# A change to a kernel

A Trainium2 kernel in Tile. Each change is traced through the code before it is run; then its result is given, and at the end why.

## The inputs

From the reference program:

~~~python
kernel_name = 'mk_conv_attn_hybrid_d2_conv_nchw256_1e4387'
~~~

The reference program's inputs, by name, type and shape:

~~~text
x: float32 [4, 256, 64, 64]
L0_conv_w_off: float32 [27, 256, 3, 3]
L0_conv_b_off: float32 [27]
L0_conv_w_conv: float32 [256, 256, 3, 3]
L1_attn_gamma: float32 [256]
L1_attn_beta: float32 [256]
L1_attn_Wq: float32 [256, 256]
L1_attn_Wk: float32 [256, 256]
L1_attn_Wv: float32 [256, 256]
L1_attn_Wg: float32 [256, 256]
L1_attn_bg: float32 [256]
L1_attn_Wo: float32 [256, 256]
L1_attn_bo: float32 [256]
L1_ffn_router_w: float32 [8, 256]
L1_ffn_w1: float32 [8, 256, 256]
L1_ffn_b1: float32 [8, 256]
L1_ffn_w2: float32 [8, 256, 256]
L1_ffn_b2: float32 [8, 256]
~~~

## The kernel

This version passes the check below. Parts that the changes do not touch are left out, as marked.

~~~python
import math
from contextlib import ExitStack
import concourse.bass as bass
import concourse.tile as tile
from concourse import mybir
from concourse.masks import make_identity
from concourse._compat import with_exitstack
F32 = mybir.dt.float32
I32 = mybir.dt.int32
AF = mybir.ActivationFunctionType
ALU = mybir.AluOpType
AX = mybir.AxisListType
PSUM = bass.MemoryType.PSUM
DRAM = bass.MemoryType.DRAM
P = 128
B, C, H, W = 4, 256, 64, 64
HW = H * W
NCH = C // P
K2 = 9
# ... lines 20 to 26 stand in the diff
CR = C + NX
BLK = 512
NT = BLK // P
RB = BLK // W
STEPS = NR * K2
NGB = 10
AHEAD = NGB + 1
LEAD, LAG = 4, 1
TAP = LAG + NT
OUT = 6
EARLIEST = 12
FIRST = 32
# ... lines 39 to 45 left out
NBLK = HW // BLK
# ... lines 47 to 54 left out
TOK = B * max(SIZES) * BLK
TB = 256
NTB = TB // P
CAP = TOK + TB
UNITS = [2 * B * n * BLK // P for n in SIZES]
# ... lines 60 to 65 left out
STATE = BLK * C // P
# ... lines 67 to 78 left out
ATT_SCALE = 1.0 / math.sqrt(DHEAD) / math.sqrt(HW)
# ... lines 80 to 102 left out
):
    nc = tc.nc
    V, S, T, G = nc.vector, nc.scalar, nc.tensor, nc.gpsimd
    const = ctx.enter_context(tc.tile_pool(name="const", bufs=1))
    dram = ctx.enter_context(tc.tile_pool(name="dram", bufs=1, space=DRAM))
    ident = const.tile([P, P], F32, name="ident")
    make_identity(nc, ident)
    ones = const.tile([P, P], F32, name="ones")
    G.memset(ones, 1.0)
    nhalf = const.tile([P, 8], F32, name="nhalf")
    G.memset(nhalf, -0.5)
    def block_diagonal(pool, name, size, value):
        m = pool.tile([P, P], F32, name=name)
        mv = m.rearrange("p (g s) -> p g s", s=size)
        G.memset(m, value)
        G.affine_select(
            out=mv, in_=mv, compare_op=ALU.is_ge, fill=0.0, base=0,
            pattern=[[-size, P // size], [0, size]], channel_multiplier=1,
        )
        G.affine_select(
            out=mv, in_=mv, compare_op=ALU.is_ge, fill=0.0, base=size - 1,
            pattern=[[size, P // size], [0, size]], channel_multiplier=-1,
# ... lines 125 to 135 left out
    def load_router(pool, name):
        t = pool.tile([P, NCH, NX], F32, name=name)
        G.memset(t[:, :, NE:], -1.0 / C)
        nc.sync.dma_start(t[:, :, :NE], router_w.rearrange("(ch p) o -> p ch o", p=P))
        return t
    def routed(rows, to, rw, ps_turned, ps_out, pool, name):
        pr, wTs = [], {}
        def turned(n):
            tp = ps_turned.tile([P, C], F32, name=f"{name}_tp{n}", tag="tp")
            for ch in range(NCH):
                T.transpose(tp[:, ch * P : (ch + 1) * P], rows[n][:, ch * P : (ch + 1) * P], ident)
            wTs[n] = pool.tile([P, C], F32, name=f"{name}_wT{n}", tag="sT")
            (V.tensor_copy if n % 2 else S.copy)(wTs[n], tp)
        def product(n):
            if not n:
                pr.append(ps_out.tile([P, len(rows), NX], F32, name=f"{name}_pr", tag="om"))
            for ch in range(NCH):
                T.matmul(
# ... lines 154 to 156 left out
        for n in range(len(rows) + 1):
            if n < len(rows):
# ... lines 159 to 162 left out
        V.tensor_copy(to, pr[0].rearrange("p (ch k) n -> p ch k n", ch=NCH))
# ... lines 164 to 173 left out
    def rstd_of(pool, var, n, name, twice=False):
        ve = pool.tile([P, n], F32, name=f"{name}_ve", tag=f"ve{n}")
        if twice:
            V.tensor_scalar(ve, var, 1.0 + EPS, EPS * EPS, ALU.mult, ALU.add)
# ... lines 178 to 180 left out
        issued.append(G.tensor_tensor(r, ve, nhalf[:, :n], ALU.pow))
        return r
    def layernorm(pool, dst, src, name, twice=False):
# ... lines 184 to 189 left out
        for i in range(NT):
            V.tensor_scalar(
                dst[:, i, :], src[:, i, :], mv[:, i, 0:1], r[:, i : i + 1],
                ALU.subtract, ALU.mult,
# ... lines 194 to 212 left out
    def squared(pool, spare, t, name):
        var = spare.tile([P, NT], F32, name=f"{name}_var", tag="e_var")
        for i in range(NT):
            junk = spare.tile([P, C], F32, name=f"{name}_sq{i}", tag="e_sq", bufs=1)
            S.activation(
# ... lines 218 to 222 left out
        V.tensor_scalar(ve, var, (1.0 + EPS) / C, EPS * EPS, ALU.mult, ALU.add)
        yield
        r = pool.tile([P, NT], F32, name=f"{name}_rstd", tag=f"rstd{NT}")
        issued.append(G.tensor_tensor(r, ve, nhalf[:, :NT], ALU.pow))
        yield
        nb = pool.tile([P, NT], F32, name=f"nb{name}", tag="nb")
        V.tensor_tensor(nb, t[:, :, CR - 1], r, ALU.mult)
        norms[name] = nb, r
        yield
    def offset(pool, name):
        mv, r = norms[name]
        nb = pool.tile([P, NT], F32, name=f"nb{name}", tag="nb")
        V.scalar_tensor_tensor(nb, mv[:, :, 0], -1.0, r, ALU.mult, ALU.mult)
        norms[name] = nb, r
    def normal(t, name, i):
        nb, r = norms[name]
        S.activation(
            t[:, i, :], t[:, i, :], AF.Identity, bias=nb[:, i : i + 1], scale=r[:, i : i + 1]
        )
    def turned_half(psum_pool, tag, t, ch, name):
        tp = psum_pool.tile([P, BLK], F32, name=f"tpb{name}_{ch}", tag=tag)
        for i in range(NT):
            T.transpose(tp[:, i * P : (i + 1) * P], t[:, i, ch * P : (ch + 1) * P], ident)
        return tp
    def scaled_half(tp, b, j, ch):
        S.activation(
            channel_major(b, j)[:, ch, :], tp, AF.Identity,
            scale=vectors[0][:, ch : ch + 1], bias=vectors[1][:, ch : ch + 1],
        )
    def products(b, j, ch):
        pending.extend(
            (j, s_, t_, ch)
            for o in range(b + 1) for s_, t_ in dict.fromkeys(((o, b), (b, o)))
        )
    def multiply(pool, parts, most):
        for _ in range(min(most, len(pending))):
            j, s_, t_, ch = pending.pop(0)
            junk = pool.tile([P, BLK], F32, name=f"junk{s_}{t_}{ch}_{j}", tag="junk")
            V.scalar_tensor_tensor(
# ... lines 262 to 268 stand in the diff
    ]
    with ExitStack() as actx:
        aw = actx.enter_context(tc.tile_pool(name="a_w", bufs=1))
        ag = actx.enter_context(tc.tile_pool(name="a_gather", bufs=1))
        asm = actx.enter_context(tc.tile_pool(name="a_sm", bufs=5))
        ast = actx.enter_context(tc.tile_pool(name="a_stage", bufs=1))
        made = actx.enter_context(ExitStack())
        ap_ = actx.enter_context(tc.tile_pool(name="a_params", bufs=2))
        azt = made.enter_context(tc.tile_pool(name="a_zt", bufs=2, side="right"))
        apad = made.enter_context(tc.tile_pool(name="a_pad", bufs=2, side="right"))
        atmp = made.enter_context(tc.tile_pool(name="a_tmp", bufs=1, side="right"))
        axs = [
            made.enter_context(tc.tile_pool(name="a_x0", bufs=1, side="right")),
            actx.enter_context(tc.tile_pool(name="a_x1", bufs=1)),
        ]
        ps_tp = actx.enter_context(tc.tile_pool(name="ps_tp", bufs=3, space=PSUM))
        ps_sum = actx.enter_context(tc.tile_pool(name="ps_sum", bufs=1, space=PSUM))
        ps_om = actx.enter_context(tc.tile_pool(name="ps_om", bufs=2, space=PSUM))
        ps_acc = actx.enter_context(tc.tile_pool(name="ps_acc", bufs=2, space=PSUM))
# ... lines 288 to 294 stand in the diff
            return nc.sync.dma_start(
                xraw[b][:, ch, cols],
                x[b, ch * P : (ch + 1) * P].rearrange("p h w -> p (h w)")[:, cols],
            )
        image_tile(0)
        for n in range(2 * NCH):
            load_piece(0, n)
        woff_sb = aw.tile([P, NCH, 3, 3, QUAD], F32, name="woff_sb")
        V.memset(woff_sb, 0.0)
        for ch in range(NCH):
            nc.sync.dma_start(
                woff_sb[:, ch, :, :, :NOFF],
# ... lines 307 to 310 left out
        nc.sync.dma_start(boff_sb[QUAD : QUAD + NOFF], b_off.unsqueeze(1))
        tap_sum = aw.tile([3 * QUAD, NOFF], F32, name="tap_sum")
        for kj in range(3):
            ps = slice(kj * QUAD, (kj + 1) * QUAD)
            V.tensor_copy(tap_sum[ps], ident[ps, kj * QUAD : kj * QUAD + NOFF])
        ocs = [aw.tile([3 * QUAD, RB, W], F32, name=f"oc{n}") for n in range(3)]
        for oc in ocs:
            V.memset(oc, 0.0)
        wconv_sb = aw.tile([P, NCH, K2, C], F32, name="wconv_sb")
        for ch in range(NCH):
            nc.sync.dma_start(wconv_sb[:, ch], w_conv[ch * P : (ch + 1) * P])
        rwc_sb = load_router(aw, "rwc_sb")
# ... lines 323 to 340 stand in the diff
            ps = slice(half * 64, half * 64 + 64)
            G.iota(
                gi[ps, 0], pattern=[[2, NR], [1, 3], [0, 3]], base=half - 1, channel_multiplier=0
            )
            G.iota(gi[ps, 1], pattern=[[0, NR], [0, 3], [1, 3]], base=-1, channel_multiplier=1)
        V.tensor_copy(grid, gi)
        params, stores = {}, {}
        def pieces(b):
            first, later = [], []
            xr = xraw[b]
            st = asm.tile([P, NCH, NBLK, V.BN_STATS_DIM], F32, name=f"gst{b}", tag="gst", bufs=1)
            mv = asm.tile([P, NCH, V.BN_AGGR_DIM], F32, name=f"gmv{b}", tag="gmv", bufs=2)
            gm = asm.tile([P, NCH], F32, name=f"gm{b}", tag="gm", bufs=2)
            dv = asm.tile([P, NCH], F32, name=f"dv{b}", tag="dv", bufs=2)
            nb = asm.tile([P, NCH], F32, name=f"nb{b}", tag="nb", bufs=2)
            ve = asm.tile([P, NCH], F32, name=f"ve{b}", tag="gve", bufs=2)
            rs = asm.tile([P, NCH], F32, name=f"rs{b}", tag="grs", bufs=2)
            pm = []
            def stats(ch, j):
                V.bn_stats(st[:, ch, j, :], xr[:, ch, j * BLK : (j + 1) * BLK])
                if j == NBLK - 1:
                    V.bn_aggr(mv[:, ch, :], st[:, ch].rearrange("p j s -> p (j s)"))
            def group_of(src):
                pm.append(ps_om.tile([P, NCH], F32, name=f"pm{b}_{len(pm)}", tag="om"))
                T.matmul(pm[-1], group_mean, src, start=True, stop=True)
            def deviations():
                V.tensor_copy(gm, pm[0])
                V.tensor_tensor(dv, mv[:, :, 0], gm, ALU.subtract)
                V.tensor_tensor(dv, dv, dv, ALU.mult)
                V.tensor_tensor(dv, dv, mv[:, :, 1], ALU.add)
            def shift():
                V.scalar_tensor_tensor(nb, gm, -1.0, rs, ALU.mult, ALU.mult)
            n = FIRST
            out_ = later if b else first
            for ch in range(NCH):
                for j in range(NBLK):
                    at = LOADS[2 * ch + 2 * j // NBLK] + LANDED + j % (NBLK // 2)
                    out_.append((at if b else n, lambda ch=ch, j=j: stats(ch, j)))
                    n += 1
            out_.append((n + 1, lambda: group_of(mv[:, :, 0])))
            out_.append((n + 2, deviations))
            out_.append((n + 3, lambda: group_of(dv)))
            out_.append((n + 4, lambda: V.tensor_scalar(ve, pm[1], EPS, None, ALU.add)))
            out_.append(
                (n + 5, lambda: G.tensor_tensor(rs, ve, nhalf[:, :NCH], ALU.pow))
            )
# ... lines 387 to 394 stand in the diff
                lo, hi = max(y0, 0), min(y0 + RB + 2, H)
                if not offsets:
                    lo, hi = y0 + 1, y0 + RB + 1
                t = {}
                between = "" if table else "_"
                def norm(ch):
                    if ch == 0:
                        t["xs"] = apad.tile(
                            [P, NCH, RB + 2, W], F32, name=f"xs{b}_{q}{between}",
                            tag="xs" if table or alone else "xs_",
                            bufs=2 if table or alone else 1,
                        )
                        if offsets and lo > y0:
                            G.memset(t["xs"][:, :, 0, :], 0.0)
                        if offsets and hi < y0 + RB + 2:
                            G.memset(t["xs"][:, :, RB + 1, :], 0.0)
                    to, of = t["xs"][:, ch, lo - y0 : hi - y0], xrv[:, ch, lo:hi]
                    scale, bias = rs[:, ch : ch + 1], nb[:, ch : ch + 1]
                    if alone:
                        V.tensor_scalar(to, of, scale, bias, ALU.mult, ALU.add)
                    else:
                        S.activation(to, of, AF.Identity, bias=bias, scale=scale)
                def turn(i):
                    xc = t["xs"][:, :, 1 : RB + 1].rearrange("p ch y x -> p ch (y x)")
                    t["tp"] = ps_tp.tile([P, C], F32, name=f"tpx{b}_{q}_{i}", tag="tp")
                    for ch in range(NCH):
                        T.transpose(
                            t["tp"][:, ch * P : (ch + 1) * P], xc[:, ch, i * P : (i + 1) * P],
                            ident,
# ... lines 424 to 435 stand in the diff
                        for two in range(2):
                            yy = q * RB + yl + 1 - two
                            stores[b] = nc.sync.dma_start(
                                tv[yy : yy + RB - 1 : 2, 1 : W + 1, two, :].rearrange(
                                    "t x c -> x t c"
                                ),
                                zt[yl * W : (yl + 1) * W],
                            )
                def rows_of(n):
                    if n == 0:
                        t["po"] = ps_om.tile([3 * QUAD, RB, W], F32, name=f"po{b}_{q}", tag="om")
                    ch, ki = divmod(n, 3)
                    T.matmul(
                        t["po"], woff_sb[:, ch, ki].rearrange("p kj o -> p (kj o)"),
                        t["xs"][:, ch, ki : ki + RB],
                        start=(n == 0), stop=(n == NCH * 3 - 1),
                    )
                oc = ocs[q % 2 if table else 2]
                def shifted(kj):
                    ps = slice(kj * QUAD, (kj + 1) * QUAD)
                    to = slice(max(0, 1 - kj), W - max(0, kj - 1))
                    of = slice(max(0, kj - 1), W - max(0, 1 - kj))
                    S.activation(
                        oc[ps, :, to], t["po"][ps, :, of], AF.Identity, bias=boff_sb[ps]
                    )
                def summed(half):
# ... lines 462 to 464 left out
                    for i in range(half * 2, half * 2 + 2):
                        T.matmul(
                            t["pt"][:, i, :], ocf[:, i * P : (i + 1) * P], tap_sum,
                            start=True, stop=True,
                        )
                def kept():
                    if b and not q:
                        oms.append(atmp.tile([P, NR, NOFF], F32, name=f"om{b}", tag="om"))
                    of[q] = oms[0][:, rows_in(q), :] if b else atmp.tile(
                        [P, NT, NOFF], F32, name=f"om{b}_{q}", tag="om_", bufs=2
                    )
# ... lines 476 to 486 stand in the diff
                if offsets:
                    for m in range(NCH * 3):
                        out_.append((at + 4 + 2 * m + m // 2, lambda m=m: rows_of(m)))
                    for kj in range(3):
                        out_.append((at + 18 + kj, lambda kj=kj: shifted(kj)))
                    out_.append((at + 22, lambda: summed(0)))
                    out_.append((at + 23, lambda: summed(1)))
                    out_.append((at + 24, kept))
                return out_
            of = {}
            def rows_in(q):
                return slice(q * NT, (q + 1) * NT)
            def positions(rows, given, at, each):
                name = f"{b}_{rows.start}"
                nr = rows.stop - rows.start
# ... lines 502 to 506 left out
                def masked():
                    S.activation(
# ... lines 509 to 511 left out
                def placed():
                    V.tensor_tensor(
                        tmp("pos", "pos"),
                        given()[:, :, : 2 * K2].rearrange("p r (k two) -> p two r k", two=2),
                        grid[:, :, rows], ALU.add,
                    )
                def indexed():
                    p0 = t["p0"]
                    V.tensor_scalar(
                        p0[:, 0], p0[:, 0], float(TW), float(TW + 1), ALU.mult, ALU.add
                    )
                    V.tensor_tensor(params[b][0][:, rows], p0[:, 0], p0[:, 1], ALU.add)
                def weighted(corner):
                    wy, wx = (("hi", "lo")[corner % 2], ("hi", "lo")[corner // 2])
                    V.tensor_tensor(
                        params[b][1][:, corner, rows], t[wy][:, 0], t[wx][:, 1], ALU.mult
                    )
                def both(key):
                    V.tensor_tensor(t[key][:, 0], t[key][:, 0], t["mask"], ALU.mult)
                def clamp():
                    V.tensor_scalar(t["pos"], t["pos"], -1.0, float(H), ALU.max, ALU.min)
# ... lines 533 to 536 left out
                def other():
                    V.tensor_scalar(tmp("hi", "pos"), t["lo"], -1.0, 1.0, ALU.mult, ALU.add)
# ... lines 539 to 564 left out
            if b:
                for q in range(NBLK):
                    block(q, n + q * PERIOD)
                n += (NBLK - 1) * PERIOD + 25
                later.append((FIRST_HALF - 1, place_for))
                later.append((BORDERS, lambda: borders_behind(stores[b])))
                half = NR // 2
                second = (n, 2) if b == B - 1 else (STEPS + SECOND_HALF, 1)
                for rows, at, each in (
                    (slice(0, half), FIRST_HALF, 1), (slice(half, NR), *second)
                ):
                    later.extend(
                        positions(rows, lambda rows=rows: oms[0][:, rows], at, each)
                    )
# ... lines 579 to 587 stand in the diff
                first.extend(positions(rows_in(q), lambda q=q: of[q], at + 25, 4))
            for q in range(EARLY, NBLK):
                at = (q - 2) * NT * K2 + 12
                block(q, at, table=False)
                assert at + 24 < OWN[q] and OWN[q] + 6 <= q * NT * K2 - AHEAD, q
                later.extend(positions(rows_in(q), lambda q=q: of[q], OWN[q], 3))
            order = {nc.vector.engine, nc.scalar.engine, nc.tensor.engine}
            with tc.manual_schedule(engines=order):
                emit(first)
            return later
        def emit(todo):
            for _, fn in sorted(todo, key=lambda p: p[0]):
                fn()
        gs = [ag.tile([P, 4 * C], F32, name=f"g{i}") for i in range(NGB)]
# ... lines 602 to 608 left out
        def gather(n):
            b, r, k = split(n)
            g = G.indirect_dma_start(
                out=gs[n % NGB], out_offset=None, in_=tables[b],
# ... lines 613 to 617 left out
            tc.declare_no_dep(g.ins, group=buffer, reason="ordered by the last corner")
# ... lines 619 to 621 left out
        def again(n):
            tc.add_manual_dep(
                gather(n + NGB).ins, last_corner[n].ins.name,
                mybir.DependencyInfo(mybir.DependencyClass.Sync, mybir.DependencyReason.DATA),
                reason="the last corner read from the buffer",
            )
        def corner0(n):
            b, r, k = split(n)
            ss[n] = asm.tile([P, C], F32, name=f"s{n}", tag="s", bufs=LEAD + 2)
            first = S.activation(
                ss[n], gs[n % NGB][:, :C], AF.Copy, scale=params[b][1][:, 0, r, k : k + 1]
            )
            tc.add_to_no_dep_group(f"buffer {n % NGB}", first.ins)
        def corner(n, c):
            if 0 <= n < B * STEPS:
                b, r, k = split(n)
                kept = partial[:, n % 2, :]
                last_corner[n] = V.scalar_tensor_tensor(
                    kept if c == 1 else ss[n], gs[n % NGB][:, c * C : (c + 1) * C],
                    params[b][1][:, c, r, k : k + 1], kept if c == 2 else ss[n], ALU.mult, ALU.add,
# ... lines 642 to 646 left out
        def turned(n):
            s = ss.pop(n)
            tps[n] = ps_tp.tile([P, C], F32, name=f"tps{n}", tag="tp")
            for ch in range(NCH):
                T.transpose(
                    tps[n][:, ch * P : (ch + 1) * P], s[:, ch * P : (ch + 1) * P], ident
                )
        def to_sbuf(n):
            tap, i = divmod(n, NT)
            if i == 0:
                sTs[tap] = asm.tile([P, NCH, BLK], F32, name=f"sT{tap}", tag="sT", bufs=2)
            S.copy(
# ... lines 659 to 661 left out
        def product(n):
            tap, part = divmod(n, NT)
            block, k = divmod(tap, K2)
            oh, ch = divmod(part, NCH)
            if k == 0 and ch == 0:
                accs[block, oh] = ps_acc.tile([P, BLK], F32, name=f"acc{block}_{oh}", tag="acc")
            T.matmul(
                accs[block, oh], wconv_sb[:, ch, k, oh * P : (oh + 1) * P], sTs[tap][:, ch, :],
# ... lines 670 to 673 left out
        def residual(block, oh):
            b, j = divmod(block, NBLK)
            if oh == 0:
                sums[block] = ast.tile([P, NCH, BLK], F32, name=f"sum{block}", tag="sum")
            V.tensor_tensor(
                sums[block][:, oh, :], accs.pop((block, oh)),
                xraw[b][:, oh, j * BLK : (j + 1) * BLK], ALU.add,
            )
        def by_token(block, i):
            backs[i] = ps_tp.tile([P, CR], F32, name=f"back{block}_{i}", tag="tp")
            for ch in range(NCH):
                T.matmul(
                    backs[i][:, ch * P : (ch + 1) * P],
                    sums[block][:, ch, i * P : (i + 1) * P], ident,
                    start=(ch == 0), stop=False, is_transpose=True,
                )
            for ch in range(NCH):
                T.matmul(
                    backs[i][:, C:CR], sums[block][:, ch, i * P : (i + 1) * P],
                    rwc_sb[:, ch, :], start=False, stop=(ch == NCH - 1),
                )
        def done(block, i):
            b, j = divmod(block, NBLK)
            if i == 0:
                outs[b] = ast.tile([P, NT, CR], F32, name=f"o{b}_{j}", tag="o")
            S.copy(outs[b][:, i, :], backs.pop(i))
            if i == NT - 1:
                nc.sync.dma_start(t1[b][PLACE[j]], outs[b])
        def ended(block):
            m = (block * K2 + K2 - 1) * NT + TAP + NCH
            for oh in range(NCH):
                put_off(m + NCH * oh, lambda oh=oh: residual(block, oh))
            for i in range(NT):
                put_off(m + OUT + 2 * i, lambda i=i: by_token(block, i))
                put_off(m + OUT + 2 * i + 1, lambda i=i: done(block, i))
        def load_later(b, i):
            with tc.issue_after(stores[b].ins):
# ... lines 711 to 721 left out
        def first_blocks():
            made.close()
            first = ctx.enter_context(tc.tile_pool(name="first", bufs=1, side="right"))
            for b, j in first_units:
                state[b, j] = first.tile([P, STATE], F32, name=f"st{b}_{j}")
# ... lines 727 to 730 left out
            vectors.extend((per_channel(gamma, "gamma_c"), per_channel(beta, "beta_c")))
            weights = [load_weight(bw, w, f"{x}_sb") for w, x in ((wq, "wq"), (wk, "wk"))]
            parts = bw.tile([P, NCH, B * B, NBLK], F32, name="parts")
# ... lines 734 to 741 left out
            def turn(b, j, ch):
                psum[0] = turned_half(ps_om, "om", bts[b, j], ch, f"{b}_{j}")
            def leave(b, j, ch):
                scaled_half(psum.pop(0), b, j, ch)
            def half(b, j, ch, w, ci):
                if ci == 0:
                    psum[0] = ps_om.tile([P, BLK], F32, name=f"pe{b}_{j}_{ch}_{w}", tag="om")
                T.matmul(
# ... lines 750 to 752 left out
            def out_of(b, j, ch, w):
                t = bqk.tile([P, BLK], F32, name=f"{'qk'[w]}e{b}_{j}_{ch}", tag="qk")
                S.copy(t, psum.pop(0))
                qks.setdefault((b, j, ch), []).append(t)
            def prepared(m, b, j):
# ... lines 758 to 765 left out
                for ch in range(NCH):
                    put(m + 5 * ch, lambda ch=ch: turn(b, j, ch))
                    put(m + 5 * ch + 4, lambda ch=ch: leave(b, j, ch))
# ... lines 769 to 829 left out
    for b in range(B):
        for j in range(NBLK):
# ... lines 832 to 834 left out
            elif (b, j) not in state:
# ... lines 836 to 839 left out
    t2 = {
        (b, j): dram.tile([P, NT, C], F32, name=f"t2_{b}_{j}")
        for b in range(B) for j in range(RELOADED)
    }
    def project(psum_pool, w, src, ch, name):
        ps = psum_pool.tile([P, BLK], F32, name=name, tag="mm")
        for ci in range(NCH):
            T.matmul(
# ... lines 848 to 852 left out
    shared = wctx.enter_context(tc.tile_pool(name="shared", bufs=2))
# ... lines 854 to 865 left out
    with ExitStack() as bctx:
# ... lines 867 to 870 left out
        ps_tp = bctx.enter_context(tc.tile_pool(name="ps_tpb", bufs=3, space=PSUM))
        ps_mm = bctx.enter_context(tc.tile_pool(name="ps_mmb", bufs=4, space=PSUM))
        def with_bias(b, j):
            G.dma_start(
                t1[b][j], bo_sb.unsqueeze(1).to_broadcast([P, NT, CR]), accum_op=ALU.add
# ... lines 876 to 878 left out
        blocks = first_units[B:] + [
            (b, j) for j in (*range(HB), *range(HB + 2, NBLK)) for b in range(B)
# ... lines 881 to 898 left out
        def turned(n):
            name = "%d_%d" % blocks[n]
            tps[n] = [turned_half(ps_tp, "tp", bts[n], ch, name) for ch in range(NCH)]
            bts.pop(n)
        def scaled(n):
            for ch, tp in enumerate(tps.pop(n)):
                scaled_half(tp, *blocks[n], ch)
        def projected(n, ch):
            b, j = blocks[n]
            if ch == 0:
                qk = [bqk.tile([P, NCH, BLK], F32, name=f"{x}{b}_{j}", tag="qk") for x in "qk"]
                for c in range(NCH):
                    qks[b, j, c] = [t[:, c, :] for t in qk]
            for dst, w in zip(qks[b, j, ch], (wq_sb, wk_sb)):
                S.copy(dst, project(ps_mm, w, channel_major(b, j), ch, f"p{n}_{w.name}_{ch}"))
        def routed_output():
            with ExitStack() as ectx:
                et = ectx.enter_context(tc.tile_pool(name="e_t", bufs=1))
                ps_e = ectx.enter_context(tc.tile_pool(name="ps_e", bufs=1, space=PSUM))
                yield from routed(
                    [wo_sb[:, ch, :] for ch in range(NCH)], wo_sb[:, :, C:].unsqueeze(2), rw_sb,
                    ps_tp, ps_e, et, "wo",
                )
                alike = et.tile([P, NCH, P], F32, name="alike")
                V.tensor_copy(alike, bo_c.unsqueeze(2).to_broadcast([P, NCH, P]))
                yield
                pb = ps_e.tile([P, 2, NX], F32, name="pb", tag="om")
                for n in range(2):
                    for ch in range(NCH):
                        T.matmul(
# ... lines 929 to 968 left out
        for b in range(EARLY_GATES):
# ... lines 970 to 972 left out
            for ch in range(NCH):
                S.activation(
# ... lines 975 to 981 left out
        T.matmul(pl, head_sum, per_ch.rearrange("p ch n -> p (ch n)"), start=True, stop=True)
        rows = NCH * B
        lg = bw.tile([P, rows, B], F32, name="lg")
        V.tensor_scalar(lg, pl.rearrange("p (r t) -> p r t", t=B), ATT_SCALE, None, ALU.mult)
        mx = bw.tile([P, rows], F32, name="mx")
        V.tensor_reduce(mx, lg, AX.X, ALU.max)
        V.tensor_tensor(
            lg, lg, mx.unsqueeze(2).to_broadcast([P, rows, B]), ALU.subtract
        )
        S.activation(lg, lg, AF.Exp)
        V.tensor_reduce(mx, lg, AX.X, ALU.add)
        V.reciprocal(mx, mx)
        V.tensor_tensor(
            att.rearrange("p ch s t -> p (ch s) t"), lg,
            mx.unsqueeze(2).to_broadcast([P, rows, B]), ALU.mult,
        )
    kept.close()
    xs_rows = [dram.tile([NE * CAP + TB, ROW], F32, name=f"xs_rows{g}") for g in range(len(SIZES))]
    ys_rows = [dram.tile([2 * TOK, C], F32, name=f"ys_rows{g}") for g in range(len(SIZES))]
    gates = route_pool.tile([P, NBLK, 2, NG], F32, name="gates")
    rank_i = route_pool.tile([P, NE], I32, name="rank_i")
    G.iota(rank_i, pattern=[[-1, NE]], base=NE, channel_multiplier=0)
# ... lines 1004 to 1006 left out
    G.iota(base0_i, pattern=[[CAP, NE]], base=0, channel_multiplier=0)
# ... lines 1008 to 1010 left out
    G.memset(earlier, 1.0)
    G.affine_select(
# ... lines 1013 to 1018 left out
    G.memset(same_expert, 1.0)
    G.memset(same_expert[:, :, 0:1], 0.0)
    place_i = route_pool.tile([P, NT], I32, name="place_i")
    G.iota(place_i, pattern=[[1, NT]], base=0, channel_multiplier=NT)
    place = route_pool.tile([P, NT, ROW - C], F32, name="place")
    G.memset(place, 0.0)
    V.tensor_copy(place[:, :, 0], place_i)
    plan_pool = ctx.enter_context(tc.tile_pool(name="plan", bufs=1, side="right"))
    scales = plan_pool.tile([P, NBLK, NG], F32, name="scales")
    shifts = plan_pool.tile([P, NBLK, NG], F32, name="shifts")
    no_row = plan_pool.tile([P, ROW], F32, name="no_row")
    G.memset(no_row, 0.0)
    G.memset(no_row[:, C : C + 1], float(TOK))
    def over_experts(ap):
        return ap.unsqueeze(2).to_broadcast([P, NG, NE])
    def over_tiles(ap):
        return ap.unsqueeze(1).to_broadcast([P, NG, NE])
    def first_max(pool, lg, name, which):
# ... lines 1037 to 1040 left out
        V.tensor_tensor(oh, oh, over_tiles(rank), ALU.mult)
# ... lines 1042 to 1047 left out
    with ExitStack() as bctx:
# ... lines 1049 to 1052 left out
        gs = early_gates
# ... lines 1054 to 1058 left out
        def spread(j, ch, images):
            for s_ in images:
                if (j, s_) not in os_:
                    os_[j, s_] = bt.tile(
                        [P, NCH, BLK], F32, name=f"mix{s_}_{j}", tag="o", bufs=B
                    )
                S.activation(
                    os_[j, s_][:, ch, :], pvs[j, 0, ch], AF.Copy, scale=att[:, ch, s_, 0:1]
                )
        def mixed(j, t_, ch, images):
            for s_ in images:
                o, a = os_[j, s_][:, ch, :], att[:, ch, s_, t_ : t_ + 1]
                V.scalar_tensor_tensor(o, pvs[j, t_, ch], a, o, ALU.mult, ALU.add)
        def gate(j, b, ch):
            if j == 0 and b < EARLY_GATES:
                return
            if (j, b) not in gs:
                gs[j, b] = shared.tile([P, NT, C], F32, name=f"gate{b}_{j}", tag="t").rearrange(
                    "p t c -> p (t c)"
                ).rearrange("p (ch n) -> p ch n", ch=NCH)
            S.activation(
                gs[j, b][:, ch, :],
# ... lines 1081 to 1089 left out
        def gated(j, b, ch):
            o, g = os_[j, b], gs[j, b]
            V.tensor_tensor(o[:, ch, :], o[:, ch, :], g[:, ch, :], ALU.mult)
        def output(j, b, half):
            o = os_[j, b]
            po = pos_[j, b, half] = ps_o.tile(
                [P, 2, BLK], F32, name=f"po{b}_{j}_{half}", tag="po"
            )
            for n in range(2):
                i = 2 * half + n
                for ch in range(NCH):
                    T.matmul(
# ... lines 1102 to 1117 left out
        def squares(j, b):
# ... lines 1119 to 1121 left out
            for i in range(NT):
                n = b * NT + i
                junk = bs.tile([P, C], F32, name=f"sq{j}_{n}", tag="sq", bufs=1)
                S.activation(
                    junk, x_[:, i, :], AF.Square, bias=mean[:, n],
                    accum_out=lns[j, b // 2][:, n % (2 * NT)].unsqueeze(1),
                )
        def pair(half):
            return slice(half * 2 * NT, (half + 1) * 2 * NT)
        def rstd(j, half):
            var = lns.pop((j, half))
            V.tensor_scalar(var, var, 1.0 / C, EPS, ALU.mult, ALU.add)
            issued.append(
                G.tensor_tensor(lns[j][0][:, pair(half)], var, nhalf, ALU.pow)
# ... lines 1136 to 1138 left out
        def shift(j, half):
            r, nb = (x[:, pair(half)] for x in lns[j])
            V.tensor_tensor(nb, ss[j][:, pair(half), NE], r, ALU.mult)
        units, ranks, slots_of = [], {}, {}
        def normed(j, b):
            x_ = token_major(b, j)
            r, nb = lns[j]
            u = us[j, b] = bu.tile([P, NT, ROW], F32, name=f"u{b}_{j}", tag="u")
            g = GROUP_OF[j]
            S.activation(
                u[:, :, C:], place, AF.Copy, bias=float((b * SIZES[g] + j - STARTS[g]) * BLK)
            )
            S.copy(u[:, :, C + 1], ranks[j][:, b * NT : (b + 1) * NT])
            for i in range(NT):
                n = b * NT + i
                S.activation(
                    u[:, i, :C], x_[:, i, :], AF.Identity,
                    bias=nb[:, n : n + 1], scale=r[:, n : n + 1],
                )
            waiting.extend(
# ... lines 1159 to 1161 left out
        def with_normed(j, b):
            x_ = token_major(b, j)
            for i in range(NT):
                n = b * NT + i
                if j < RELOADED:
                    S.activation(
# ... lines 1168 to 1170 left out
                else:
                    V.tensor_scalar(
                        x_[:, i, :], x_[:, i, :], scales[:, j, n : n + 1],
                        shifts[:, j, n : n + 1], ALU.mult, ALU.add,
# ... lines 1175 to 1177 left out
        def ready(last=NBLK):
            if units and units[0][0] < last and len(waiting) <= 12:
# ... lines 1180 to 1187 left out
        def pick(j, part):
            r, nb = lns[j]
            if part == 0:
                lg = ss.pop(j)[:, :, :NE]
                mean = bs.tile([P, NG, NE], F32, name=f"mean{j}", tag="lg", bufs=1)
                V.tensor_tensor(mean, over_tiles(rsum), over_experts(nb), ALU.mult)
                V.tensor_tensor(lg, lg, over_experts(r), ALU.mult)
# ... lines 1195 to 1199 left out
            V.scalar_tensor_tensor(lg, oh1, -3.0e38, lg, ALU.mult, ALU.add)
# ... lines 1201 to 1206 left out
            V.tensor_tensor_scan(
                upto.rearrange("p e n -> p (e n)"),
                same_expert.rearrange("p e n -> p (e n)"),
                c.rearrange("p e n -> p (e n)"), 0.0, ALU.mult, ALU.add,
# ... lines 1211 to 1213 left out
        def gating(j):
            dl = dls.pop(j)
            S.activation(gates[:, j, 0], dl, AF.Sigmoid)
            S.activation(gates[:, j, 1], dl, AF.Sigmoid, scale=-1.0)
        def count(j):
            c, upto, oh1, oh2 = picked[j]
            pool, tag = routing_banks[-1]
            pp = pool.tile([P, BLK], F32, name=f"pp{j}", tag=tag)
            of_tiles = pp[:, : NE * NG]
            T.matmul(of_tiles, ones, upto.rearrange("p e n -> p (e n)"), start=True, stop=False)
# ... lines 1224 to 1277 left out
        def block(j):
            last = j > 0
# ... lines 1280 to 1409 left out
        def plan(g):
# ... lines 1411 to 1416 left out
            n, whole = small("n", I32), small("whole", I32)
# ... lines 1418 to 1493 left out
        def fill(g):
            for e in range(-1, NE):
                end = NE * CAP
                if e >= 0:
                    end = nc.sync.value_load(
# ... lines 1499 to 1508 left out
        G.iota(tile_i, pattern=[[1, MOST]], base=0, channel_multiplier=0)
# ... lines 1510 to 1569 left out
    ps_tp = ctx.enter_context(tc.tile_pool(name="ps_tpm", bufs=2, space=PSUM))
    ps_h = ctx.enter_context(tc.tile_pool(name="ps_hm", bufs=2, space=PSUM))
    ps_y = ctx.enter_context(tc.tile_pool(name="ps_ym", bufs=2, space=PSUM))
    ps_f = ctx.enter_context(tc.tile_pool(name="ps_fm", bufs=1, space=PSUM))
# ... lines 1574 to 1587 left out
    def turned_in(n):
        g, q = tiles[n]
        xt, nt = xts.pop(n), subtiles(n)
        tp = ps_tp.tile([P, NCH, TB], F32, name=f"tpx{n}", tag="tp")[:, :, : nt * P]
        for ch in range(NCH):
# ... lines 1593 to 1603 left out
        places[n] = mt.tile([P, NTB], I32, name=f"to{n}", tag="to", bufs=8)[:, :nt]
        V.tensor_tensor(places[n], second, xt[:, :, C], ALU.add)
    def hidden(n):
        w, xT = w1s.pop(n), xTs.pop(n)
        w1_sb = w[:, : NCH * C].rearrange("p (ch o) -> p ch o", ch=NCH)
        rows = subtiles(n) * P
# ... lines 1610 to 1621 left out
    def result(n):
# ... lines 1623 to 1625 left out
        py = ps_y.tile([P, NTB, C], F32, name=f"py{n}", tag="y")[:, :nt]
# ... lines 1627 to 1636 left out
        to = places.pop(n)
# ... lines 1638 to 1646 left out
    yks, rs, oTs = {}, {}, {}
# ... lines 1648 to 1657 left out
    def results(g, n, at_end=False):
        j, b, i = ends_at(g, n)
        whole = at_end and g == final
# ... lines 1661 to 1693 left out
    def leaving(g, n, at_end=False):
# ... lines 1695 to 1703 left out
        tp = (ps_tp if at_end else ps_f).tile(
            [P, NCH, 2 * P], F32, name=f"tpo{g}_{n}", tag="tp"
        )
        for ch in range(NCH):
# ... lines 1708 to 1721 left out
    last = NBLK - 1
# ... lines 1723 to 1731 left out
    after = 8
# ... lines 1733 to 1743 left out
        ended.extend((g, n) for n in range(pieces_of[g]))
# ... lines 1745 to 1785 left out
        ended.extend((final, n) for n in range(pieces_of[final]))
# ... lines 1787 to 1831 left out
~~~

## The check

Each version is built for the chip and then run in the instruction-level simulator with its race detector on. The run must end, and the outputs must be finite and agree with the reference within bounds. A version can fail by a data race, a semaphore race, a deadlock, NaN or inf, wrong values, a read of memory that it has not written, or a refusal by the build. The simulator fills memory that was never written with NaN and refuses most reads of bytes that still belong to an earlier tile. Tile gives a tile its slot at its first write; tiles of one tag take their slots in the order in which the code first writes them, while other ready work may be reordered; a deadlock over slots is found when the kernel is built.

## Change 1, to the kernel above

~~~diff
--- before.py
+++ after.py
@@ -20,7 +20,9 @@
 NR = HW // P
 NOFF = 3 * K2
 QUAD = 32
-TH, TW = H + 2, W + 3
+TH, TW = H + 2, W + 1
+ENTRIES = TH * TW + 2
+PADDED = H * TW
 HEADS, DHEAD = 8, 32
 NE = 8
 NX = NE + 1
@@ -262,7 +264,7 @@
                 junk, qks[s_, j, ch][0], 1.0, qks[t_, j, ch][1],
                 ALU.mult, ALU.mult, accum_out=parts[:, ch, s_ * B + t_, j : j + 1],
             )
-    tables = [dram.tile([TH * TW, 2 * C], F32, name=f"table{b}") for b in range(B)]
+    tables = [dram.tile([ENTRIES, 2 * C], F32, name=f"table{b}") for b in range(B)]
     t1 = [
         [dram.tile([P, NT, CR], F32, name=f"t1_{b}_{j}") for j in range(NBLK)]
         for b in range(B)
@@ -288,7 +290,9 @@
         group_mean = block_diagonal(aw, "group_mean", GROUP, 1.0 / GROUP)
         xraw = {}
         def image_tile(b):
-            xraw[b] = axs[b % 2].tile([P, NCH, HW], F32, name=f"xraw{b}", tag="xraw")
+            size = PADDED if b % 2 else HW
+            t = axs[b % 2].tile([P, NCH, size], F32, name=f"xraw{b}", tag="xraw")
+            xraw[b] = t[:, :, :HW]
         def load_piece(b, n):
             ch, h = divmod(n, 2)
             cols = slice(h * HW // 2, (h + 1) * HW // 2)
@@ -323,18 +327,20 @@
         zeros = aw.tile([P, C], F32, name="zeros")
         G.memset(zeros, 0.0)
         def borders(b):
-            tv = tables[b].rearrange("(y x) (two c) -> y x two c", x=TW, two=2)
-            zv = zeros.unsqueeze(1)
-            nc.sync.dma_start(tv[0, 1 : W + 1, 0, :], zeros[:W, :C])
-            nc.sync.dma_start(tv[H, 1 : W + 1, 1, :], zeros[:W, :C])
-            nc.sync.dma_start(tv[H + 1], zv[:TW].to_broadcast([TW, 2, C]))
-            nc.sync.dma_start(tv[: H + 1, 0], zv[: H + 1].to_broadcast([H + 1, 2, C]))
-            nc.sync.dma_start(
-                tables[b].rearrange("(y x) (two c) -> y (x two) c", x=TW, two=2)[
-                    : H + 1, 2 * (W + 1) :
-                ],
-                zv[: H + 1].to_broadcast([H + 1, 4, C]),
-            )
+            te = tables[b].rearrange("e (two c) -> e two c", two=2)
+            last = H * TW
+            nc.sync.dma_start(te[:TW, 0], zeros[:TW])
+            nc.sync.dma_start(te[:1, 1], zeros[:1])
+            nc.sync.dma_start(te[last + TW + 1 :, 0], zeros[: TW + 1])
+            nc.sync.dma_start(te[last + 1 : last + 1 + P, 1], zeros)
+            nc.sync.dma_start(te[last + 1 + P :, 1], zeros[: 2 * TW + 1 - P])
+            if b:
+                nc.sync.dma_start(
+                    te[TW : last + 1 : TW],
+                    zeros[:H].unsqueeze(1).to_broadcast([H, 2, C]),
+                )
+            else:
+                nc.sync.dma_start(te[TW : TW + 1, 0], zeros[:1])
         grid = aw.tile([P, 2, NR, K2], F32, name="grid")
         gi = atmp.tile([P, 2, NR, K2], I32, name="gi", tag="ki32")
         for half in range(2):
@@ -387,8 +393,36 @@
             out_.append((n + 7, shift))
             n += 8
             xrv = xr.rearrange("p ch (h w) -> p ch h w", w=W)
-            tv = tables[b].rearrange("(y x) (two c) -> y x two c", x=TW, two=2)
+            tv = tables[b][: TH * TW].rearrange("(y x) (two c) -> y x two c", x=TW, two=2)
             oms = []
+            whole = None if b else axs[1].tile([P, NCH, PADDED], F32, name="padded", tag="xraw")
+            def padded_rows(q, ch):
+                rows = slice(q * RB, (q + 1) * RB)
+                at = whole[:, ch].rearrange("p (y x) -> p y x", x=TW)
+                V.tensor_scalar(
+                    at[:, rows, :W], xrv[:, ch, rows], rs[:, ch : ch + 1], nb[:, ch : ch + 1],
+                    ALU.mult, ALU.add,
+                )
+            def padded_tile(q, i):
+                n = q * NT + i
+                at = slice(n * P, min((n + 1) * P, PADDED))
+                size = at.stop - at.start
+                zt = gs[q].rearrange("p (t c) -> p t c", c=C)
+                tp = ps_tp.tile([P, C], F32, name=f"tpx{b}_{q}_{i}", tag="tp")
+                for ch in range(NCH):
+                    T.transpose(tp[:size, ch * P : (ch + 1) * P], whole[:, ch, at], ident)
+                (V.tensor_copy if i == NT - 1 else S.copy)(zt[:size, i, :], tp[:size])
+                if i < NT - 1 and at.stop < PADDED:
+                    return
+                te = tables[b].rearrange("e (two c) -> e two c", two=2)
+                for two in range(2):
+                    to = q * BLK + (1 if two else TW + 1)
+                    stores[b] = nc.sync.dma_start(
+                        te[to : to + i * P + size, two].rearrange(
+                            "(t p) c -> p t c", t=i + 1
+                        ),
+                        zt[:size, : i + 1],
+                    )
             def block(q, at, table=True, offsets=True, alone=False):
                 out_ = [] if alone else later
                 y0 = q * RB - 1
@@ -424,12 +458,9 @@
                         )
                 def leave(i):
                     if i == 0:
-                        t["zt"] = (
-                            gs[q].rearrange("p (t c) -> p t c", c=C) if alone
-                            else azt.tile([P, NT, C], F32, name=f"zt{b}_{q}", tag="zt")
-                        )
+                        t["zt"] = azt.tile([P, NT, C], F32, name=f"zt{b}_{q}", tag="zt")
                     zt = t["zt"]
-                    (V.tensor_copy if alone and i == NT - 1 else S.copy)(zt[:, i, :], t["tp"])
+                    S.copy(zt[:, i, :], t["tp"])
                     if i < NT - 1:
                         return
                     for yl in range(2):
@@ -476,11 +507,7 @@
                     V.tensor_copy(of[q], t["pt"])
                 out_.append((at, lambda: norm(0)))
                 out_.append((at + 1, lambda: norm(1)))
-                if alone and table:
-                    for i in range(NT):
-                        out_.append((at + 10 + 2 * i, lambda i=i: turn(i)))
-                        out_.append((at + 11 + 2 * i, lambda i=i: leave(i)))
-                elif table:
+                if table:
                     for i in range(NT):
                         out_.append((at + 3 + 4 * i, lambda i=i: turn(i)))
                         out_.append((at + 4 + 4 * i, lambda i=i: leave(i)))
@@ -579,9 +606,15 @@
                 assert n + 16 <= STEPS - AHEAD, n
                 return later
             place_for()
-            for q in range(NBLK):
-                first.extend(block(q, n + 10 * q, offsets=False, alone=True))
-            n += 10 * NBLK + 8
+            for q in range(NBLK + 1):
+                at = n + 10 * q
+                if q < NBLK:
+                    for ch in range(NCH):
+                        first.append((at + ch, lambda q=q, ch=ch: padded_rows(q, ch)))
+                for i in range(NT if q < NBLK else 1):
+                    first.append((at + 10 + 2 * i, lambda q=q, i=i: padded_tile(q, i)))
+            G.memset(whole.rearrange("p ch (y x) -> p ch y x", x=TW)[:, :, :, W:], 0.0)
+            n += 10 * NBLK + 18
             for q in range(EARLY):
                 at = n + 20 * q
                 first.extend(block(q, at, table=False, alone=True))
~~~

### Trace

1. The diff, hunk by hunk.
 - Constants: TW goes from 67 to 65, so TH*TW = 66*65 = 4290. ENTRIES = 4292 and PADDED = 64*65 = 4160 are new.
 - `tables[b]` becomes [4292, 512] in DRAM.
 - `image_tile`: odd images take a [128, 2, 4160] tile, of which `xraw[b]` shows the first 4096 columns.
 - `borders`: a new set of zero stores, with a branch on `b`.
 - `pieces`: `tv` covers the first 4290 entries. `whole` (pool `axs[1]`, tag "xraw"), `padded_rows` and `padded_tile` are new, for image 0 only.
 - `leave` and the scheduling list drop the `alone and table` case.
 - Image 0 now runs 9 groups of padded tiles and one GpSimd memset of the pad column.

2. Index map. `indexed` computes y*65 + 66 + x, and `clamp` keeps positions in [-1, 64]. The smallest entry is -65+66-1 = 0; the largest is 4160+66+64 = 4290. A gather fills 4*C values from rows of 2*C, so it reads entries e and e+1, at most 4291. ENTRIES = 4292 holds that. Part of the gather's arguments is in lines left out.

3. Meaning of an entry. The block stores put image row r at `tv` row r+1 with two=0 and row r with two=1. Entry (y+1)*65+(x+1) therefore holds pixel (y, x) in half 0 and (y+1, x) in half 1. With 65 columns, the pixel right of row y shares its entry with the pixel left of row y+1.

4. Image 0, tiles. For q=0, i=3: `at` = 384..512, size 128, and the store covers 512 entries from 66 (half 0) or 1 (half 1). For q=7, i=3: n=31 and `at.stop` = 4096, with stores from 3650 and 3585. For q=8, i=0: `at` = 4096..4160, size 64; the early return is skipped because `at.stop` equals PADDED, and 64 entries go to 4162..4225 and 4097..4160. `gs[8]` exists since NGB = 10. In total half 0 is written on 66..4225 and half 1 on 1..4160.

5. Image 0, borders. Half 0: `te[:TW, 0]` gives 0..64, the else branch gives 65, and `te[last + TW + 1 :, 0]` gives 4226..4291, 66 rows against `zeros[: TW + 1]`. Half 1: entry 0, then 4161..4288 (128 rows), then 4289..4291 (3 rows against 130+1-128 = 3). Both halves of image 0 are complete.

6. `whole` before its reads. Columns 0..63 of each row come from `padded_rows`, column 64 from `G.memset(whole.rearrange(...)[:, :, :, W:], 0.0)`. That memset is written into the code before `emit(first)`, and so before the transposes. Tile 3 of group q ends at column 512q+511, which is in row (512q+511)//65: row 7 for q=0 and row 63 for q=7, inside the rows 8q..8q+7 already normalised. The pad of the last row belongs to the memset. No byte is missing.

7. Does the shared tag block image 1? `whole` is first written in `pieces(0)`; `xraw[1]` has its own load, whose issuing lines are partly left out. With one buffer the later load must wait for the transposes of `whole`, which wait for nothing of image 1 in the printed lines. Nothing closes a cycle here. Transposes read SBUF and write `ps_tp`, and evacuation is by Vector or Scalar; the Trainium skill's PSUM page permits both to read there.

8. Images 1 to 3, half 1. The block stores write columns 1..64 of rows 0..63, that is up to 63*65+64 = 4159. Column 0: entry 0 by `te[:1, 1]`, then 65..4160 by `te[TW : last + 1 : TW]` (64 entries, matching `zeros[:H]`). From 4161 on, the two zero stores. Complete.

9. Images 1 to 3, half 0. 0..64 by `te[:TW, 0]`. Column 0 of rows 1..64 by the strided store, whose last entry is 4160. Columns 1..64 of rows 1..64 by the blocks, the last being 4161..4224. Then `te[last + TW + 1 :, 0]` begins at 4160+66 = 4226. Is entry 4225 half 0 written by anything? For image 0 the trailing pad of the stream writes it (step 4). For `b` > 0 the block's slice `1 : W + 1` stops at 4224 and the strided store stops at 4160. No printed line writes it. Its 256 floats stay unwritten in three tables, each of which is a DRAM tile of its own name in a pool with bufs=1.

10. Is entry 4225 read? It is pixel (63, 64), shared with (64, -1). Sampling cell (63, 63) gives e = 63*65+66+63 = 4224 and reads 4225 as e+1. Cell (63, 64), or (64, -1), gives e = 4225. Output pixel (63, 63) at its centre tap, (62, 62) at tap (+1, +1), (62, 63), (63, 62) and the right-edge taps all fall at or beside those cells, with clamping pulling more in. Over three images it would take improbable offsets for none to hit; zero offsets hit outright. The needed value is 0 in that half.

11. What follows. The unwritten bytes are NaN in the simulator. `corner` multiplies each gathered quarter by a weight and adds; a weight of 0 times NaN is still NaN. The sum is transposed and multiplied by `wconv_sb`, so the NaN reaches the output pixels of that image, and then the attention statistics. The mask in `both` only scales weights and cannot clear it.

12. Ranking. The strided border store ends one row early for `b` > 0, leaving half 0 of entry 4225 unwritten. This does not depend on schedule and needs only ordinary offsets. No earlier fault was found; space totals and part of the gather's arguments lie in omitted lines. The forecast is that the gather brings in NaN from fill values and the run stops on a non-finite value; the same cause could instead be reported as a read of unwritten memory.

Verdict before the run: it produces NaN or inf (chance of passing: 6 in 100).

### Result

The version produced NaN or inf.

~~~text
NonfiniteError: table1_74 has 256 nan elements, 0.1953125% of the runs that the gather moves
~~~

## Trying a fix

Step 9 found it: half 0 of entry 4225 is unwritten for `b` > 0. `table1_74` is image 1's table; its 256 NaN are one half entry, and 0.1953125% is 256 of the 128 * 1024 elements that one gather moves.

~~~diff
--- before.py
+++ after.py
@@ -332,5 +332,6 @@
             nc.sync.dma_start(te[:TW, 0], zeros[:TW])
             nc.sync.dma_start(te[:1, 1], zeros[:1])
-            nc.sync.dma_start(te[last + TW + 1 :, 0], zeros[: TW + 1])
+            tail = last + TW + (0 if b else 1)
+            nc.sync.dma_start(te[tail:, 0], zeros[: ENTRIES - tail])
             nc.sync.dma_start(te[last + 1 : last + 1 + P, 1], zeros)
             nc.sync.dma_start(te[last + 1 + P :, 1], zeros[: 2 * TW + 1 - P])
~~~

For images 1 to 3 the tail store now covers 4225..4291, 67 rows from `zeros[:67]`, and meets the blocks' last entry 4224 without overlap. Image 0 keeps 66 rows, because its padded stream writes 4225. The number of stores and the on-chip space stay as they were. What remains is a second fault that the NaN hid, in left-out ordering such as `borders_behind`, or in values; a pass is likely. Chance of passing: 88 in 100.

The patched version passed the check.

The pass confirms that half 0 of entry 4225 was the fault and shows no second one behind it; the patched version was not run on a chip. The patch cures the fault: it supplies the missing zeros with no added wait and gives up none of the change. Image 0's tail is as it was. Lengthening the strided store by one entry, to 4225, would also write the missing half; that was not run.

## Why change 1 failed

The code and the check decide it: each half of an entry that a gather can reach must be written, since the simulator fills unwritten memory with NaN. Before the change the two pads were separate entries, zeroed by the right-edge store and `tv[H + 1]`.

A chip could be harmed too: the code reads leftover DRAM bytes where zero padding is meant, and wherever the corner weight is not 0 they enter the sum (not run).

The trace in hindsight. Step 9 decided it, and step 10 showed that ordinary positions reach the entry. The result settles step 10's doubt whether offsets hit it, for `table1`, and step 12's doubt between NaN and another report. Step 11's path on to the output was not run, since the report names the gather; one detail of it is wrong, since the first quarter is scaled by `corner0` and not by `corner`. Steps 2 and 7 rested in part on left-out lines, the gather's arguments and the issue of image 1's load; the patched version passed with both unchanged.

To carry over. When padding columns are merged so that neighbouring rows share an entry, list the written ranges of each half for each image's path, and see that they leave no gap among the indices that a gather can reach. The largest index alone would not show this hole, since 4226..4291 were written.
